# A change to a kernel

A Trainium2 kernel in raw Bass. Each change is traced through the code before it is run; then its result is given, and at the end why.

## The inputs

The reference program's inputs, by name, type and shape:

~~~text
L0_attn_x: float32 [16, 256, 128]
L0_attn_w_q: float32 [16, 128, 64]
L0_attn_w_k: float32 [16, 128, 64]
L0_attn_w_v: float32 [16, 128, 64]
L0_attn_w_o: float32 [1024, 128]
L0_ffn_gate_weight: float32 [8, 128]
L0_ffn_ln_gamma: float32 [128]
L0_ffn_ln_beta: float32 [128]
L0_ffn_wi: float32 [8, 128, 512]
L0_ffn_wo: float32 [8, 512, 128]
L0_ffn_conf_w1: float32 [64, 128]
L0_ffn_conf_b1: float32 [64]
L0_ffn_conf_w2: float32 [1, 64]
L0_ffn_conf_b2: float32 [1]
L0_ffn_comp_w: float32 [1, 128]
L0_ffn_comp_b: float32 [1]
~~~

## The kernel

This version passes the check below. Parts that the changes do not touch are left out, as marked.

~~~python
import numpy as np
import concourse.bass as bass
from concourse import mybir
from contextlib import ExitStack
F32 = mybir.dt.float32
F32R = mybir.dt.float32r
BF16 = mybir.dt.bfloat16
I32 = mybir.dt.int32
ALU = mybir.AluOpType
ACT = mybir.ActivationFunctionType
AX = mybir.AxisListType
P = 128
D = 128
NB, SEQ = 16, 256
NT = NB * SEQ // P
NH, DK = 16, 64
NPAIR = NH // 2
NE, FF = 8, 512
# ... lines 19 to 21 left out
GT = 8
NG = NT // GT
BT = SEQ // P
EPS = 1e-5
SCALE = 1.0 / float(np.sqrt(DK))
NOSLOT = 2 * SLOTS
ROW_RES, ROW_ID, ROW_WT, ROW = D, 2 * D, 2 * D + 1, 2 * D + 2
NOTOK = 2 * NT * P
def macaron_kernel(nc, x, w_qT, w_kT, w_v, w_o, gate, gamma, beta, wi, wo, ident_in, before_in, ebase_in, rev_in,
                   noslot_in, tokid_in, empty_in, out):
    ctx = ExitStack()
    with ctx:
        def sb(name, shape, dt=F32):
            return ctx.enter_context(nc.sbuf_tensor(name, shape, dt))
        def sem(name):
            return ctx.enter_context(nc.semaphore(name))
        X = sb("X", [P, NT, D])
        ident = sb("ident", [P, P])
        before = sb("before", [P, P], BF16)
# ... lines 41 to 47 left out
        gateT = sb("gateT", [P, NE])
        mhalf = sb("mhalf", [P, GT])
        epsc = sb("epsc", [P, GT])
        wqT = sb("wqT", [P, NPAIR, D])
        wkT = sb("wkT", [P, NPAIR, D])
        wv = sb("wv", [P, NH * DK])
        wvh = sb("wvh", [P, NH * DK], F32R)
        wvl = sb("wvl", [P, NH * DK], F32R)
        wos = sb("wos", [P, NPAIR, D])
        ah = sb("ah", [P, NH, D], F32R)
        al = sb("al", [P, NH, D], F32R)
        shared = [sb(f"shared{q}", [P, GT * ROW]) for q in range(NG)]
        class Routing:
            def __init__(self, f, n, ring):
                self.n, self.ring = n, ring
                small = ("mean", "diff", "m2", "var", "vare", "rs", "t1", "t2", "t3", "rs2", "rst", "amul", "lmax",
                         "cmax", "rank", "base", "keep", "den", "rden", "d1", "d2", "d3")
                wide = ("dlt", "exl", "cand", "hotf", "lg", "rkp", "rk", "rsel", "bsel")
# ... lines 66 to 70 left out
                self.tiles["tot"] = [sb(f"r{f}_tot{q}", [P, NE]) for q in range(ring)]
                self.tiles["hot"] = [sb(f"r{f}_hot{q}", [P, n, NE], BF16) for q in range(ring)]
                self.tiles["dest"] = [sb(f"r{f}_dest{q}", [P, n], I32) for q in range(ring)]
                self.tiles["tokT"] = [sb(f"r{f}_tokT{q}", [P, n, P]) for q in range(1)] * ring
                self.tiles["row"] = ([t[:].rearrange("p (n r) -> p n r", r=ROW) for t in shared] if f == 0 else
# ... lines 76 to 79 left out
        rt = [Routing(0, GT, NG), Routing(1, BT, 1)]
# ... lines 81 to 83 left out
        ewo = [sb(f"ewo{e}", [P, NI, D]) for e in range(NE)]
# ... lines 85 to 88 left out
        eres = [sb(f"eres{i}", [P, 2, D]) for i in range(2)]
        c_st = sb("c_st", [P, BT, 6])
        c_mean, c_diff, c_m2, c_var_, c_vare, c_rs, c_mul, c_add = [
            sb(f"c_{k}", [P, BT]) for k in ("mean", "diff", "m2", "var", "vare", "rs", "mul", "add")]
        ya = sb("ya", [P, BT, D])
        x1 = [sb(f"x1{i}", [P, BT, D]) for i in range(2)]
        x1y = [sb(f"x1y{i}", [P, BT, D]) for i in range(2)]
        x2 = sb("x2", [P, BT, D])
        yTh = [sb(f"yTh{i}", [P, SEQ], F32R) for i in range(2)]
        yTl = [sb(f"yTl{i}", [P, SEQ], F32R) for i in range(2)]
        Gh = [sb(f"Gh{i}", [P, 2 * SEQ], F32R) for i in range(2)]
        Gl = [sb(f"Gl{i}", [P, 2 * SEQ], F32R) for i in range(2)]
        V = sb("V", [P, BT, NH * DK])
        mx = [sb(f"mx{i}", [P, 4]) for i in range(4)]
        nbias = [sb(f"nbias{i}", [P, 4]) for i in range(4)]
        sums = [sb(f"sums{i}", [P, 4]) for i in range(4)]
        rsum = [sb(f"rsum{i}", [P, 4]) for i in range(4)]
        prob = [shared[i // 2][:, (i % 2) * 4 * SEQ:(i % 2 + 1) * 4 * SEQ]
                .rearrange("p (c h k) -> p c h k", c=2, h=2) for i in range(4)]
        probT = [[sb(f"probT{i}{h}", [P, 2, SEQ]) for h in range(2)] for i in range(2)]
        zT = [shared[2 + i][:, 0:NPAIR * SEQ].rearrange("p (k q) -> p k q", k=NPAIR) for i in range(2)]
        SC = [[ctx.enter_context(nc.psum_tensor(f"SC{i}{c}", [P, 512], F32)) for c in range(2)] for i in range(2)]
        PT = [ctx.enter_context(nc.psum_tensor(f"PT{h}", [P, 512], F32)) for h in range(2)]
        PJ = ctx.enter_context(nc.psum_tensor("PJ", [P, 512], F32))
        Z = ctx.enter_context(nc.psum_tensor("Z", [P, 512], F32))
        disp = [nc.dram_tensor(f"disp{f}", [SLOTS, ROW], F32, kind="Internal").ap() for f in range(2)]
        x1_dram = nc.dram_tensor("x1_dram", [NT * P, D], F32, kind="Internal").ap()
# ... lines 116 to 120 left out
        R = []
        for f in range(2):
            R.append({k: sem(f"f{f}_{k}") for k in (
                "stats", "var_ready", "rstd_ready", "norm", "y_done", "tok_done", "tT_ps", "tT_ready", "logit_ps",
                "delta_ready", "exl_ready", "hot_ready", "hots", "rank_ps", "seen_done", "final", "dest_ready",
                "pool", "scattered", "first", "x_done", "stored", "logit_read", "rank_read", "aff", "id_set")})
# ... lines 127 to 134 left out
        yT_ps, yT_hi, yT_lo = sem("yT_ps"), sem("yT_hi"), sem("yT_lo")
        g_ps, g_hi, g_lo = sem("g_ps"), sem("g_hi"), sem("g_lo")
        v_ps, v_ready = sem("v_ps"), sem("v_ready")
        scores_ps, max_done, bias_ready = sem("scores_ps"), sem("max_done"), sem("bias_ready")
        exp_done, rsum_ready, prob_ready = sem("exp_done"), sem("rsum_ready"), sem("prob_ready")
        pT_ps, pT_even, pT_odd = sem("pT_ps"), sem("pT_even"), sem("pT_odd")
        z_ps, z_ready = sem("z_ps"), sem("z_ready")
        o_ps, o_added = sem("o_ps"), sem("o_added")
        block = ctx.enter_context(nc.Block())
        ABANK = [SC[1][0], SC[1][1], PT[0], PT[1]]
# ... lines 145 to 151 left out
        def dve_var(dve, stats, chain_sem, mean, diff, m2, vare, var, base, done):
# ... lines 153 to 160 left out
            nc.vector.scalar_tensor_tensor(var, m2, 1.0 / D, diff, ALU.mult, ALU.add).then_inc(chain_sem, 1)
            dve.wait_ge(chain_sem, k + 6)
            nc.vector.tensor_scalar(vare, var, EPS, None, ALU.add).then_inc(done, 1)
        def is_first(i, n=1):
            return isinstance(i, int) and i < n
        def route_stats(dve, f, i, xs):
            r, s, n = rt[f], R[f], rt[f].n
# ... lines 168 to 173 left out
        def route_rstd(pool, f, i):
            r, s, b = rt[f], R[f], i * 4
# ... lines 176 to 186 left out
        def route_norm(dve, f, i, xs, ids):
            r, s, n = rt[f], R[f], rt[f].n
            row = r("row", i)
# ... lines 190 to 194 left out
            nc.vector.scalar_tensor_tensor(cadd[:], rs[:], -0.5, mean[:], ALU.mult, ALU.mult).then_inc(s["aff"], 1)
            dve.wait_ge(s["norm"], i + 1)
            if r.ring == 1 and not is_first(i):
                dve.wait_ge(s["scattered"], i * n * 16)
                dve.wait_ge(s["stored"], i * 16)
            for j in range(n):
                ins = nc.vector.tensor_scalar(row[:, j, 0:D], xs[:, j, :], mean[:, j:j + 1], rst[:, j:j + 1],
                                              ALU.subtract, ALU.mult)
            ins.then_inc(s["tok_done"], 1)
            dve.wait_ge(s["aff"], 2 * i + 2)
            for j in range(n):
                ins = nc.vector.tensor_scalar(row[:, j, ROW_RES:ROW_RES + D], xs[:, j, :], amul[:, j:j + 1],
# ... lines 207 to 218 stand in the diff
            nc.vector.tensor_tensor(r("dlt", i)[:], lg, bc(r("lmax", i)[:], NE), ALU.subtract) \
                .then_inc(s["delta_ready"], 1)
            dve.wait_ge(s["delta_ready"], i + 1)
            nc.vector.scalar_tensor_tensor(cand, r("dlt", i)[:], 0.0, rev[:].unsqueeze(1).to_broadcast([P, n, NE]),
                                           ALU.is_ge, ALU.mult).then_inc(s["hots"], 1)
            dve.wait_ge(s["hots"], b + 2)
            nc.vector.tensor_reduce(r("cmax", i)[:], cand, AX.X, ALU.max).then_inc(s["hots"], 1)
            dve.wait_ge(s["hots"], b + 3)
            nc.vector.tensor_tensor(hotf, cand, bc(r("cmax", i)[:], NE), ALU.is_equal).then_inc(s["hots"], 1)
# ... lines 228 to 241 stand in the diff
            if is_first(i):
                dve.wait_ge(consts, 5)
            else:
                dve.wait_ge(s["seen_done"], i)
            dve.wait_ge(s["rank_read"], i + 1)
            tt(r("rk", i)[:], r("rkp", i)[:], r.seen[:].unsqueeze(1).to_broadcast([P, n, NE]), ALU.add).then_inc(fin, 1)
            dve.wait_ge(fin, b + 3)
            tt(r.seen[:], r("tot", i)[:], r.seen[:], ALU.add).then_inc(s["seen_done"], 1)
            tt(r("rsel", i)[:], r("rk", i)[:], hotf, ALU.mult).then_inc(fin, 1)
            nc.vector.tensor_reduce(r("base", i)[:], r("bsel", i)[:], AX.X, ALU.add).then_inc(fin, 1)
            nc.vector.reciprocal(r("rden", i)[:], r("den", i)[:]).then_inc(fin, 1)
            dve.wait_ge(fin, b + 4)
            nc.vector.tensor_reduce(r("rank", i)[:], r("rsel", i)[:], AX.X, ALU.add).then_inc(fin, 1)
            dve.wait_ge(fin, b + 7)
            ts(r("keep", i)[:], r("rank", i)[:], float(CAP), None, ALU.is_lt).then_inc(fin, 1)
            tt(r("d1", i)[:], r("rank", i)[:], r("base", i)[:], ALU.add).then_inc(fin, 1)
            dve.wait_ge(fin, b + 9)
            tt(r("d2", i)[:], r("d1", i)[:], noslot[:, 0:n], ALU.subtract).then_inc(fin, 1)
            stt(row[:, :, ROW_WT], r("keep", i)[:], 0.5, r("rden", i)[:], ALU.mult, ALU.mult).then_inc(s["id_set"], 1)
            dve.wait_ge(fin, b + 10)
            tt(r("d3", i)[:], r("d2", i)[:], r("keep", i)[:], ALU.mult).then_inc(fin, 1)
            dve.wait_ge(s["id_set"], 2 * i + 2)
            dve.wait_ge(fin, b + 11)
            tt(r("dest", i)[:], r("d3", i)[:], noslot[:, 0:n], ALU.add).then_inc(s["dest_ready"], 1)
        def route_scatter(pool, f, i):
            r, s = rt[f], R[f]
            for j in range(r.n):
                nc.gpsimd.indirect_dma_start(
                    out=disp[f][:, :], out_offset=bass.IndirectOffsetOnAxis(r("dest", i)[:, j:j + 1], 0),
                    in_=r("row", i)[:, j, :], in_offset=None, bounds_check=SLOTS - 1,
                    oob_is_err=False).then_inc(s["scattered"], 16)
        def pe_ranks(f, i, ps):
            r, n = rt[f], rt[f].n
            hot = r("hot", i)
            for j in range(n + 1):
                earlier = list(range(min(j, n)))
                if j < n:
                    ins = nc.tensor.matmul(ps[:, j, :], before[:], hot[:, j, :], start=True, stop=not earlier)
                for k in earlier:
                    ins = nc.tensor.matmul(ps[:, j, :], ones[:], hot[:, k, :], start=j == n and k == 0,
                                           stop=k == earlier[-1])
            return ins
        UPS = [[SC[1][0], SC[1][1]], [PT[0], PT[1]]]
        DNS = [PJ, Z]
# ... lines 286 to 291 left out
        def pe_expert_in(pe, E):
# ... lines 293 to 295 left out
            for c in range(2):
                ins = nc.tensor.transpose(SC[0][E % 2][:, c * P:(c + 1) * P], ein[E % 4][:, c, 0:D], ident[:])
# ... lines 298 to 308 left out
        def pe_expert_down(pe, E):
# ... lines 310 to 312 left out
            for c in range(2):
                for i in range(NI):
                    ins = nc.tensor.matmul(DNS[E % 2][:, c * D:(c + 1) * D], ehT[E % 2][:, i, c * P:(c + 1) * P],
# ... lines 316 to 324 left out
        def dve_expert_in(dve, E):
# ... lines 326 to 328 left out
            nc.vector.tensor_scalar(einT[E % 2][:], SC[0][E % 2][:, 0:CAP], gcol[:], bcol[:],
                                    ALU.mult, ALU.add).then_inc(ein_ready, 1)
        def dve_expert_out(dve, E):
# ... lines 332 to 336 left out
            for c in range(2):
                ins = nc.vector.scalar_tensor_tensor(
                    eres[par][:, c, :], DNS[par][:, c * D:(c + 1) * D], rows[:, c, ROW_WT:ROW_WT + 1],
                    rows[:, c, ROW_RES:ROW_RES + D], ALU.mult, ALU.add)
# ... lines 341 to 348 left out
                    oob_is_err=False).then_inc(eres_out[E % 2], 16)
        def ahead(f, first, second):
            first(NE * f)
            for E in range(NE * f, NE * f + NE):
                if E + 1 < NE * f + NE:
                    first(E + 1)
                second(E)
        def sp_experts(sp, f):
            sp.wait_ge(R[f]["scattered"], NT * 16)
            for E in range(NE * f, NE * f + NE):
                sp_rows(sp, E)
# ... lines 360 to 369 stand in the diff
            return b * NPAIR + p
        def run(eng, batch):
            batch(0, 0)
            batch(1, 1)
            with eng.Fori(1, NB // 2 - 1) as k:
                batch(2 * k, 0)
                batch(2 * k + 1, 1)
            batch(NB - 2, 0)
            batch(NB - 1, 1)
            batch(NB, 0)
            batch(NB + 1, 1)
        def seq(b):
            return slice(BT * b, BT * b + BT) if isinstance(b, int) else bass.ds(BT * b, BT)
        def back(b, p, k):
            return (b, p - k) if p >= k else (b - 1, p - k + NPAIR)
        def fwd(b, p):
            return (b, p + 1) if p + 1 < NPAIR else (b + 1, 0)
        @block.sync
        def _(sp):
# ... lines 389 to 399 left out
            sp.dma_start(wos[:], w_o.rearrange("(a p) d -> p a d", p=P)).then_inc(watt_in, 16)
# ... lines 401 to 403 left out
            for g in range(NG):
                sp.wait_ge(R[0]["x_done"], g + 1)
                sp.dma_start(x1t[:, g * GT:(g + 1) * GT, :], rt[0]("row", g)[:, :, ROW_RES:ROW_RES + D]) \
                    .then_inc(R[0]["stored"], 16)
# ... lines 408 to 415 left out
            def batch(b, par):
                if valid(b + 2):
                    load_x1(b + 2, par)
                if valid(b - 1):
                    sp.wait_ge(R[1]["x_done"], b)
                    sp.dma_start(ot[:, seq(b - 1), :], rt[1]("row", 0)[:, :, ROW_RES:ROW_RES + D]) \
                        .then_inc(R[1]["stored"], 16)
# ... lines 423 to 428 left out
            sp.wait_ge(R[1]["stored"], 16 * NB)
        @block.gpsimd
        def _(pool):
# ... lines 432 to 434 left out
            nc.gpsimd.memset(rt[0].seen[:], 0.0).then_inc(consts, 1)
            nc.gpsimd.memset(rt[1].seen[:], 0.0).then_inc(consts, 1)
            pool.wait_ge(consts, 5)
            def scatter(g):
                pool.wait_ge(R[0]["dest_ready"], g + 1)
# ... lines 440 to 448 left out
            nc.gpsimd.tensor_tensor(wvl[:], wv[:], wvh[:].bitcast(F32), ALU.subtract).then_inc(wv_lo, 1)
            pool.wait_ge(R[0]["stored"], 16 * NG)
# ... lines 451 to 453 left out
            def prep_rstd(b):
                pool.wait_ge(c_var, b + 1)
                nc.gpsimd.tensor_tensor(c_rs[:], c_vare[:], mhalf[:, 0:BT], ALU.pow).then_inc(c_rstd, 1)
            def batch(b, par):
                for p in range(NPAIR):
                    pb, pp = back(b, p, 1)
                    if p == 4 and valid(b - 2):
                        pool.wait_ge(R[1]["dest_ready"], b - 1)
                    if valid(pb):
                        pool.wait_ge(rsum_ready, at(pb, pp) + 1)
                        q = pp % 4
                        v = prob[q][:].rearrange("p c h k -> p (c h) k")
                        nc.gpsimd.tensor_tensor(v, v, bc(rsum[q][:], SEQ), ALU.mult).then_inc(prob_ready, 1)
                    if p == 1 and valid(b + 1):
                        prep_rstd(b + 1)
                    if p == 4 and valid(b - 2):
                        route_scatter(pool, 1, 0)
                    if p == 4 and valid(b - 1):
# ... lines 472 to 474 left out
            pool.wait_ge(R[1]["stored"], 16 * NB)
# ... lines 476 to 478 left out
        def _(act):
            for tile, source in ((ident, ident_in), (tri_f, before_in), (tokid, tokid_in), (gcol, gamma), (bcol, beta),
                                 (gateT, gate), (rev, rev_in), (ebase, ebase_in), (noslot, noslot_in)):
# ... lines 482 to 485 left out
            def route_tT(f, i, banks, width):
                r, s = rt[f], R[f]
                for k, bank in enumerate(banks):
                    act.wait_ge(s["tT_ps"], len(banks) * i + k + 1)
                    nc.scalar.activation(r("tokT", i)[:].rearrange("p n q -> p (n q)")[:, k * width:(k + 1) * width],
                                         bank[:, 0:width], ACT.Identity, bias=bcol[:], scale=gcol[:]) \
                        .then_inc(s["tT_ready"], 1)
            def route_exp(f, i):
                r, s = rt[f], R[f]
                act.wait_ge(s["delta_ready"], i + 1)
                nc.scalar.activation(r("exl", i)[:], r("dlt", i)[:], ACT.Exp).then_inc(s["exl_ready"], 1)
            for g in range(NG):
                route_tT(0, g, [SC[0][0], SC[0][1]], 512)
                route_exp(0, g)
            act.wait_ge(watt_in, 64)
            nc.scalar.activation(wvh[:], wv[:], ACT.Copy).then_inc(wv_hi, 1)
            for q in range(4):
                act.wait_ge(a_ps, q + 1)
                nc.scalar.activation(heads4(ah, q), four(ABANK[q]), ACT.Copy).then_inc(a_hi, 1)
            for E in range(NE):
# ... lines 506 to 522 stand in the diff
                        zpar = par if p >= 4 else 1 - par
# ... lines 524 to 541 stand in the diff
                        if not (isinstance(tb, int) and at(tb, tp) < 2):
# ... lines 543 to 560 stand in the diff
            g_hi_part(0, 0)
            run(act, batch)
            for E in range(NE, 2 * NE):
                act_expert(act, E)
        @block.vector
        def _(dve):
            logits8 = PJ[:, 0:GT * NE].rearrange("p (n e) -> p n e", e=NE)
            ranks8 = Z[:, 0:(GT + 1) * NE].rearrange("p (n e) -> p n e", e=NE)
            def stats(g):
                dve.wait_ge(x_in[g], 16)
                route_stats(dve, 0, g, X[:, g * GT:(g + 1) * GT, :])
# ... lines 572 to 580 stand in the diff
            stats(1)
            for stage, g in ((norm, 0), (stats, 2), (pick, 0), (norm, 1), (final, 0), (stats, 3), (pick, 1), (norm, 2),
                             (final, 1), (pick, 2), (norm, 3), (final, 2), (pick, 3), (final, 3)):
                stage(g)
            for q in range(4):
                dve.wait_ge(a_hi, q + 1)
                nc.vector.tensor_tensor(heads4(al, q), four(ABANK[q]), heads4(ah, q).bitcast(F32),
                                        ALU.subtract).then_inc(a_lo, 1)
            ahead(0, lambda E: dve_expert_in(dve, E), lambda E: dve_expert_out(dve, E))
            def prep_stats(b, par):
                dve.wait_ge(x1_in[par], 8 * (b - par) + 16)
                for j in range(BT):
# ... lines 593 to 597 left out
            def prep_norm(b, par):
                dve.wait_ge(c_rstd, b + 1)
                nc.vector.tensor_scalar(c_mul[:], c_rs[:], 1.0, None, ALU.add).then_inc(c_aff, 1)
                nc.vector.scalar_tensor_tensor(c_add[:], c_rs[:], -1.0, c_mean[:], ALU.mult, ALU.mult) \
                    .then_inc(c_aff, 1)
                if not is_first(b):
                    dve.wait_ge(yT_ps, b)
                for j in range(BT):
                    ins = nc.vector.tensor_scalar(ya[:, j, :], x1[par][:, j, :], c_mean[:, j:j + 1],
                                                  c_rs[:, j:j + 1], ALU.subtract, ALU.mult)
                ins.then_inc(ya_ready, 1)
            def prep_x1y(b, par):
                dve.wait_ge(c_aff, 2 * b + 2)
                for j in range(BT):
                    ins = nc.vector.tensor_scalar(x1y[par][:, j, :], x1[par][:, j, :], c_mul[:, j:j + 1],
                                                  c_add[:, j:j + 1], ALU.mult, ALU.add)
# ... lines 614 to 620 stand in the diff
                nc.vector.tensor_tensor(Gl[p % 2][:], PJ[:], Gh[p % 2][:].bitcast(F32), ALU.subtract) \
                    .then_inc(g_lo, 1)
            def batch(b, par):
                for p in range(NPAIR):
                    nb, np_ = fwd(b, p)
                    if valid(nb):
                        g_lo_part(nb, np_)
                    if valid(b):
                        g = at(b, p)
                        for c in range(2):
                            dve.wait_ge(scores_ps, 2 * g + c + 1)
                            ins = nc.vector.tensor_reduce(
                                mx[p % 4][:, 2 * c:2 * c + 2],
                                SC[p % 2][c][:].rearrange("p (h k) -> p h k", h=2), AX.X, ALU.max)
                        ins.then_inc(max_done, 1)
                        dve.wait_ge(max_done, g + 1)
                        nc.vector.tensor_scalar(nbias[p % 4][:], mx[p % 4][:], -SCALE, None,
                                                ALU.mult).then_inc(bias_ready, 1)
                    pb, pp = back(b, p, 1)
                    if valid(pb):
                        dve.wait_ge(exp_done, 2 * at(pb, pp) + 2)
                        if not (isinstance(pb, int) and at(pb, pp) < 4):
# ... lines 643 to 657 stand in the diff
                        if not (isinstance(tb, int) and at(tb, tp) < 2):
                            dve.wait_ge(z_ps, at(tb, tp) - 1)
                        nc.vector.tensor_copy(probT[tp % 2][1][:].rearrange("p j q -> p (j q)"),
# ... lines 661 to 675 stand in the diff
            prep_lo(0, 0)
            g_lo_part(0, 0)
            run(dve, batch)
            ahead(1, lambda E: dve_expert_in(dve, E), lambda E: dve_expert_out(dve, E))
        @block.tensor
        def _(pe):
            pe.wait_ge(const_in, 144)
            pe.wait_ge(consts, 5)
            pe.wait_ge(before_ready, 1)
            r, s = rt[0], R[0]
            for g in range(NG):
                pe.wait_ge(s["tok_done"], g + 1)
                if g:
                    pe.wait_ge(s["tT_ready"], 2 * g)
                for j in range(GT):
                    ins = nc.tensor.transpose(SC[0][j // 4][:, (j % 4) * P:(j % 4 + 1) * P],
                                              r("row", g)[:, j, 0:D], ident[:])
                    if j % 4 == 3:
                        ins.then_inc(s["tT_ps"], 1)
                pe.wait_ge(s["tT_ready"], 2 * g + 2)
                if g:
                    pe.wait_ge(s["logit_read"], g)
                for j in range(GT):
                    ins = nc.tensor.matmul(PJ[:, j * NE:(j + 1) * NE], r("tokT", g)[:, j, :], gateT[:],
                                           start=True, stop=True)
                ins.then_inc(s["logit_ps"], 1)
                pe.wait_ge(s["hot_ready"], g + 1)
                if g:
                    pe.wait_ge(s["rank_read"], g)
                pe_ranks(0, g, Z[:, 0:(GT + 1) * NE].rearrange("p (n e) -> p n e", e=NE)).then_inc(s["rank_ps"], 1)
            pe.wait_ge(watt_in, 64)
            for q in range(4):
                for k in range(4):
                    h = 8 * (q // 2) + 2 * k + q % 2
                    half = slice(DK * (h % 2), DK * (h % 2) + DK)
                    ins = nc.tensor.matmul(ABANK[q][:, k * D:(k + 1) * D], wqT[half, h // 2, :],
                                           wkT[half, h // 2, :], start=True, stop=True)
                ins.then_inc(a_ps, 1)
            pe.wait_ge(a_lo, 4)
            pe.wait_ge(R[0]["rank_read"], NG)
# ... lines 716 to 719 left out
            def take(b, kind, u, db):
                if last[0] is not None:
                    k, lu, ldb = last[0]
                    s, per = PJ_READ[k]
                    pe.wait_ge(s, per * (b + ldb) + lu + 1)
                last[0] = (kind, u, db)
            def pe_yT(b, par):
                pe.wait_ge(ya_ready, b + 1)
                for j in range(BT):
                    ins = nc.tensor.transpose(PJ[:, j * P:(j + 1) * P], ya[:, j, :], ident[:])
                ins.then_inc(yT_ps, 1)
            def pe_g(b, p, par):
                if p == 0:
                    pe.wait_ge(yT_lo, b + 1)
                for h in range(2):
                    hh = 2 * p + h
                    o = PJ[:, h * SEQ:(h + 1) * SEQ]
                    nc.tensor.matmul(o, ah[:, hh, :], yTh[par][:], start=True, stop=False)
                    nc.tensor.matmul(o, al[:, hh, :], yTh[par][:], start=False, stop=False)
                    ins = nc.tensor.matmul(o, ah[:, hh, :], yTl[par][:], start=False, stop=True)
                ins.then_inc(g_ps, 1)
            def pe_transpose_probs(b, p, h):
                tb, tp = back(b, p, 2)
                if valid(tb):
                    g = at(tb, tp)
                    if h == 0:
                        pe.wait_ge(prob_ready, g + 1)
                    if not (isinstance(tb, int) and g < 1):
                        pe.wait_ge([pT_even, pT_odd][h], g)
                    for j in range(2):
                        for c in range(2):
                            ins = nc.tensor.transpose(
# ... lines 752 to 757 stand in the diff
                    if valid(nb):
                        take(b, "g", np_, 0 if p + 1 < NPAIR else 1)
                        pe_g(nb, np_, par if p + 1 < NPAIR else 1 - par)
                    if valid(b):
                        g = at(b, p)
                        pe.wait_ge(g_lo, g + 1)
# ... lines 764 to 769 stand in the diff
                                nc.tensor.matmul(o, Gh[p % 2][:, q], yTh[par][:], start=True, stop=False)
                                nc.tensor.matmul(o, Gh[p % 2][:, q], yTl[par][:], start=False, stop=False)
# ... lines 772 to 828 stand in the diff
                                    Z[DK * h:DK * h + DK, 0:SEQ], V[:, j, (2 * zp + h) * DK:(2 * zp + h + 1) * DK],
                                    probT[zp % 2][h][:, j, :], start=j == 0, stop=j == 1)
                        ins.then_inc(z_ps, 1)
                k, u, db = last[0]
                last[0] = (k, u, db - 1)
            take(0, "yT", 0, 0)
            pe_yT(0, 0)
            take(0, "g", 0, 0)
            pe_g(0, 0, 0)
            run(pe, batch)
            pe.wait_ge(R[1]["rank_read"], NB)
            ahead(1, lambda E: (pe_expert_in(pe, E), pe_expert_up(pe, E)), lambda E: pe_expert_down(pe, E))
_INS = ["x", "w_qT", "w_kT", "w_v", "w_o", "gate", "gamma", "beta", "wi", "wo", "ident", "before", "ebase", "rev",
        "noslot", "tokid", "empty"]
def kernel(**inputs):
# ... lines 844 to 847 left out
    data = {
        "x": a["L0_attn_x"],
        "w_qT": a["L0_attn_w_q"].transpose(0, 2, 1).reshape(NH * DK, D),
        "w_kT": a["L0_attn_w_k"].transpose(0, 2, 1).reshape(NH * DK, D),
        "w_v": a["L0_attn_w_v"].transpose(1, 0, 2).reshape(D, NH * DK),
        "w_o": a["L0_attn_w_o"],
        "gate": a["L0_ffn_gate_weight"].T,
        "gamma": a["L0_ffn_ln_gamma"].reshape(D, 1),
        "beta": a["L0_ffn_ln_beta"].reshape(D, 1),
        "wi": a["L0_ffn_wi"],
        "wo": a["L0_ffn_wo"],
        "ident": np.eye(P, dtype=np.float32),
# ... lines 860 to 869 left out
    for name in _INS:
        v = np.ascontiguousarray(data[name])
        arrays[f"in_{name}_dram"] = v
        args.append(nc.dram_tensor(f"in_{name}_dram", v.shape, mybir.dt.from_np(v.dtype), kind="ExternalInput").ap())
    out = nc.dram_tensor("out_0_dram", (NB, SEQ, D), F32, kind="ExternalOutput").ap()
# ... lines 875 to 877 left out
~~~

## The check

Each version is built for the chip and then run in the instruction-level simulator with its race detector on. The run must end, and the outputs must be finite and agree with the reference within bounds. A version can fail by a data race, a semaphore race, a deadlock, NaN or inf, wrong values, a read of memory that it has not written, or a refusal by the build. The simulator fills memory that was never written with NaN and refuses most reads of bytes that still belong to an earlier tile. The race detector takes semaphore waits and drains, with what follows from them, as order. Queue order serves between TensorE's matmuls and transposes, except in the row-tile case below; on another engine it does not order a compute instruction's write after an earlier compute instruction's read, whatever the distance. It also counts as data races, when nothing orders them, two engines on one PSUM bank and 32-partition quadrant, reads included; two matmuls from different row tiles of one tiling mode into one bank and quadrant; and two Pool instructions in which different Q7 cores both read or both write the same 16 partitions, the cores being counted from each operand's start partition. A wait on an engine's compute instruction covers its earlier compute instructions. Most reads of SBUF or PSUM bytes last written under another tensor's name are refused, padding included.

## Change 1, to the kernel above

~~~diff
--- before.py
+++ after.py
@@ -207,12 +207,13 @@
                                               cadd[:, j:j + 1], ALU.mult, ALU.add)
             ins.then_inc(s["x_done"], 1)
             nc.vector.tensor_copy(row[:, :, ROW_ID], ids).then_inc(s["id_set"], 1)
-        def route_pick(dve, f, i, logits):
+        def read_logits(dve, f, i, logits):
+            dve.wait_ge(R[f]["logit_ps"], i + 1)
+            nc.vector.tensor_copy(rt[f]("lg", i)[:], logits).then_inc(R[f]["logit_read"], 1)
+        def route_pick(dve, f, i):
             r, s, n = rt[f], R[f], rt[f].n
             b = i * 4
             lg, cand, hotf = r("lg", i)[:], r("cand", i)[:], r("hotf", i)[:]
-            dve.wait_ge(s["logit_ps"], i + 1)
-            nc.vector.tensor_copy(lg, logits).then_inc(s["logit_read"], 1)
             dve.wait_ge(s["logit_read"], i + 1)
             nc.vector.tensor_reduce(r("lmax", i)[:], lg, AX.X, ALU.max).then_inc(s["hots"], 1)
             dve.wait_ge(s["hots"], b + 1)
@@ -228,14 +229,16 @@
             dve.wait_ge(s["hots"], b + 4)
             nc.vector.tensor_copy(r("hot", i)[:], hotf).then_inc(s["hot_ready"], 1)
         N_FINAL = 11
-        def route_final(dve, f, i, ranks):
+        def read_ranks(dve, f, i, ranks):
+            r, n = rt[f], rt[f].n
+            dve.wait_ge(R[f]["rank_ps"], i + 1)
+            nc.vector.tensor_copy(r("rkp", i)[:], ranks[:, 0:n, :])
+            nc.vector.tensor_copy(r("tot", i)[:], ranks[:, n, :]).then_inc(R[f]["rank_read"], 1)
+        def route_final(dve, f, i):
             r, s, n = rt[f], R[f], rt[f].n
             b = i * N_FINAL
             fin, hotf, row = s["final"], r("hotf", i)[:], r("row", i)
             tt, ts, stt = nc.vector.tensor_tensor, nc.vector.tensor_scalar, nc.vector.scalar_tensor_tensor
-            dve.wait_ge(s["rank_ps"], i + 1)
-            nc.vector.tensor_copy(r("rkp", i)[:], ranks[:, 0:n, :])
-            nc.vector.tensor_copy(r("tot", i)[:], ranks[:, n, :]).then_inc(s["rank_read"], 1)
             tt(r("bsel", i)[:], hotf, ebase[:].unsqueeze(1).to_broadcast([P, n, NE]), ALU.mult).then_inc(fin, 1)
             dve.wait_ge(s["exl_ready"], i + 1)
             nc.vector.tensor_reduce(r("den", i)[:], r("exl", i)[:], AX.X, ALU.add).then_inc(fin, 1)
@@ -360,10 +363,12 @@
         x1t = x1_dram.rearrange("(t p) d -> p t d", p=P)
         xt = x.rearrange("b (t p) d -> p (b t) d", p=P)
         ot = out.rearrange("b (t p) d -> p (b t) d", p=P)
-        EXTRA = {0: [("v", 0, 0)], 1: [("v", 1, 0)], 2: [("rank", 0, -2)], 3: [("o", 0, -1)],
-                 4: [("v", 2, 0), ("yT", 0, 1)], 5: [("v", 3, 0)], 6: [("tT", 0, -1)], 7: [("logit", 0, -1)]}
-        PJ_READ = {"g": (g_lo, NPAIR), "v": (v_ready, 4), "rank": (R[1]["rank_read"], 1), "o": (o_added, 1),
-                   "yT": (yT_lo, 1), "tT": (R[1]["tT_ready"], 1), "logit": (R[1]["logit_read"], 1)}
+        NV = 4 * BT
+        VPS = Z[:, SEQ:2 * SEQ]
+        HALF = PJ[:, 0:SEQ]
+        MIDDLE = {2: ("rank", -2), 3: ("o", -1), 4: ("yT", 1), 6: ("tT", -1), 7: ("logit", -1)}
+        PJ_READ = {"g": (g_lo, NPAIR), "rank": (R[1]["rank_read"], 1), "o": (o_added, 1), "yT": (yT_lo, 1),
+                   "tT": (R[1]["tT_ready"], 1), "logit": (R[1]["logit_read"], 1)}
         def valid(b):
             return not isinstance(b, int) or 0 <= b < NB
         def at(b, p):
@@ -506,17 +511,21 @@
                 act_expert(act, E)
             def prep_hi(b, par):
                 act.wait_ge(yT_ps, b + 1)
-                nc.scalar.activation(yTh[par][:], PJ[:, 0:SEQ], ACT.Copy).then_inc(yT_hi, 1)
+                nc.scalar.activation(yTh[par][:], HALF, ACT.Copy).then_inc(yT_hi, 1)
             def g_hi_part(b, p):
                 act.wait_ge(g_ps, at(b, p) + 1)
                 if not (isinstance(b, int) and at(b, p) < 2):
                     act.wait_ge(scores_ps, 2 * at(b, p) - 2)
                 nc.scalar.activation(Gh[p % 2][:], PJ[:], ACT.Copy).then_inc(g_hi, 1)
+            def exps(p, c):
+                for h in range(2):
+                    k = 2 * c + h
+                    ins = nc.scalar.activation(
+                        prob[p % 4][:, c, h, :], SC[p % 2][c][:, h * SEQ:(h + 1) * SEQ], ACT.Exp,
+                        bias=nbias[p % 4][:, k:k + 1], scale=SCALE, accum_out=sums[p % 4][:, k:k + 1])
+                ins.then_inc(exp_done, 1)
             def batch(b, par):
                 for p in range(NPAIR):
-                    nb, np_ = fwd(b, p)
-                    if valid(nb):
-                        g_hi_part(nb, np_)
                     zb, zp = back(b, p, 4)
                     if valid(zb):
                         act.wait_ge(z_ps, at(zb, zp) + 1)
@@ -524,18 +533,21 @@
                         if not is_first(zb, 2):
                             act.wait_ge(o_ps, zb - 1)
                         nc.scalar.activation(zT[zpar][:, zp, :], Z[:, 0:SEQ], ACT.Copy).then_inc(z_ready, 1)
+                    nb, np_ = fwd(b, p)
+                    if valid(nb):
+                        g_hi_part(nb, np_)
                     pb, pp = back(b, p, 1)
                     if valid(pb):
                         act.wait_ge(bias_ready, at(pb, pp) + 1)
                         if not (isinstance(pb, int) and at(pb, pp) < 4):
                             act.wait_ge(pT_ps, 2 * at(pb, pp) - 6)
-                        for c in range(2):
-                            for h in range(2):
-                                k = 2 * c + h
-                                ins = nc.scalar.activation(
-                                    prob[pp % 4][:, c, h, :], SC[pp % 2][c][:, h * SEQ:(h + 1) * SEQ], ACT.Exp,
-                                    bias=nbias[pp % 4][:, k:k + 1], scale=SCALE, accum_out=sums[pp % 4][:, k:k + 1])
-                            ins.then_inc(exp_done, 1)
+                        exps(pp, 0)
+                    if valid(b):
+                        act.wait_ge(v_ps, NV * b + p + 1)
+                        nc.scalar.activation(V[:, p % BT, (p // BT) * SEQ:(p // BT + 1) * SEQ], VPS,
+                                             ACT.Copy).then_inc(v_ready, 1)
+                    if valid(pb):
+                        exps(pp, 1)
                     tb, tp = back(b, p, 2)
                     if valid(tb):
                         act.wait_ge(pT_ps, 2 * at(tb, tp) + 1)
@@ -543,18 +555,10 @@
                             act.wait_ge(z_ps, at(tb, tp) - 1)
                         nc.scalar.activation(probT[tp % 2][0][:].rearrange("p j q -> p (j q)"), PT[0][:],
                                              ACT.Copy).then_inc(pT_even, 1)
-                    for kind, u, db in EXTRA[p]:
-                        tb = b + db
-                        if not valid(tb):
-                            continue
-                        if kind == "v":
-                            act.wait_ge(v_ps, 4 * tb + u + 1)
-                            nc.scalar.activation(V[:, u % 2, (u // 2) * 512:(u // 2 + 1) * 512], PJ[:],
-                                                 ACT.Copy).then_inc(v_ready, 1)
-                        elif kind == "yT":
-                            prep_hi(tb, 1 - par)
-                        elif kind == "tT":
-                            route_tT(1, tb, [PJ], SEQ)
+                    if p == 4 and valid(b + 1):
+                        prep_hi(b + 1, 1 - par)
+                    if p == 6 and valid(b - 1):
+                        route_tT(1, b - 1, [HALF], SEQ)
                     if p == 0 and valid(b - 2):
                         route_exp(1, b - 2)
             prep_hi(0, 0)
@@ -572,9 +576,11 @@
             def norm(g):
                 route_norm(dve, 0, g, X[:, g * GT:(g + 1) * GT, :], tokid[:, g * GT:(g + 1) * GT])
             def pick(g):
-                route_pick(dve, 0, g, logits8)
+                read_logits(dve, 0, g, logits8)
+                route_pick(dve, 0, g)
             def final(g):
-                route_final(dve, 0, g, ranks8)
+                read_ranks(dve, 0, g, ranks8)
+                route_final(dve, 0, g)
             stats(0)
             dve.wait_ge(const_in, 144)
             nc.vector.tensor_copy(before[:], tri_f[:]).then_inc(before_ready, 1)
@@ -614,7 +620,7 @@
                 ins.then_inc(x_plus_ya, 1)
             def prep_lo(b, par):
                 dve.wait_ge(yT_hi, b + 1)
-                nc.vector.tensor_tensor(yTl[par][:], PJ[:, 0:SEQ], yTh[par][:].bitcast(F32),
+                nc.vector.tensor_tensor(yTl[par][:], HALF, yTh[par][:].bitcast(F32),
                                         ALU.subtract).then_inc(yT_lo, 1)
             def g_lo_part(b, p):
                 dve.wait_ge(g_hi, at(b, p) + 1)
@@ -643,15 +649,15 @@
                             dve.wait_ge(prob_ready, at(pb, pp) - 3)
                         nc.vector.reciprocal(rsum[pp % 4][:], sums[pp % 4][:]).then_inc(rsum_ready, 1)
                     if p == 2 and valid(b - 2):
-                        route_final(dve, 1, b - 2, PJ[:, 0:(BT + 1) * NE].rearrange("p (n e) -> p n e", e=NE))
+                        read_ranks(dve, 1, b - 2, PJ[:, 0:(BT + 1) * NE].rearrange("p (n e) -> p n e", e=NE))
                     if p == 3 and valid(b - 1):
                         dve.wait_ge(o_ps, b)
-                        nc.vector.tensor_tensor(x2[:], PJ[:, 0:BT * D].rearrange("p (t d) -> p t d", d=D),
+                        nc.vector.tensor_tensor(x2[:], HALF.rearrange("p (t d) -> p t d", d=D),
                                                 x1y[1 - par][:], ALU.add).then_inc(o_added, 1)
                     if p == 4 and valid(b + 1):
                         prep_lo(b + 1, 1 - par)
                     if p == 7 and valid(b - 1):
-                        route_pick(dve, 1, b - 1, PJ[:, 0:BT * NE].rearrange("p (n e) -> p n e", e=NE))
+                        read_logits(dve, 1, b - 1, PJ[:, 0:BT * NE].rearrange("p (n e) -> p n e", e=NE))
                     tb, tp = back(b, p, 2)
                     if valid(tb):
                         dve.wait_ge(pT_ps, 2 * at(tb, tp) + 2)
@@ -661,15 +667,19 @@
                                               PT[1][:]).then_inc(pT_odd, 1)
                     if p == 0 and valid(b + 1):
                         prep_stats(b + 1, 1 - par)
+                    if p == 2 and valid(b + 1):
+                        prep_norm(b + 1, 1 - par)
+                    if p == 2 and valid(b - 2):
+                        route_final(dve, 1, b - 2)
                     if p == 3 and valid(b - 1):
                         dve.wait_ge(o_added, b)
                         route_stats(dve, 1, b - 1, x2)
-                    if p == 2 and valid(b + 1):
-                        prep_norm(b + 1, 1 - par)
                     if p == 4 and valid(b + 1):
                         prep_x1y(b + 1, 1 - par)
                     if p == 5 and valid(b - 1):
                         route_norm(dve, 1, b - 1, x2, tokid[:, seq(b - 1)])
+                    if p == 7 and valid(b - 1):
+                        route_pick(dve, 1, b - 1)
             prep_stats(0, 0)
             prep_norm(0, 0)
             prep_x1y(0, 0)
@@ -752,6 +762,49 @@
                                 PT[h][:, j * SEQ + c * P:j * SEQ + (c + 1) * P],
                                 prob[tp % 4][:, c, h, j * P:(j + 1) * P], ident[:])
                     ins.then_inc(pT_ps, 1)
+            def pe_v(b, par, p):
+                zb, zp = back(b, p, 4)
+                if valid(zb):
+                    pe.wait_ge(z_ready, at(zb, zp) + 1)
+                part = slice((p // BT) * SEQ, (p // BT + 1) * SEQ)
+                t = slice((p % BT) * P, (p % BT + 1) * P)
+                nc.tensor.matmul(VPS, yTh[par][:, t], wvh[:, part], start=True, stop=False)
+                nc.tensor.matmul(VPS, yTh[par][:, t], wvl[:, part], start=False, stop=False)
+                nc.tensor.matmul(VPS, yTl[par][:, t], wvh[:, part], start=False, stop=True).then_inc(v_ps, 1)
+            def middle(b, par, p):
+                kind, db = MIDDLE[p]
+                tb = b + db
+                if not valid(tb):
+                    return
+                if kind == "yT":
+                    take(b, kind, 0, db)
+                    pe_yT(tb, 1 - par)
+                elif kind == "o":
+                    pe.wait_ge(z_ready, at(tb, NPAIR - 1) + 1)
+                    take(b, kind, 0, db)
+                    for c in range(BT):
+                        for k in range(NPAIR):
+                            ins = nc.tensor.matmul(PJ[:, c * D:(c + 1) * D], zT[1 - par][:, k, c * P:(c + 1) * P],
+                                                   wos[:, k, :], start=k == 0, stop=k == NPAIR - 1)
+                    ins.then_inc(o_ps, 1)
+                elif kind == "tT":
+                    pe.wait_ge(R[1]["tok_done"], tb + 1)
+                    take(b, kind, 0, db)
+                    for j in range(BT):
+                        ins = nc.tensor.transpose(PJ[:, j * P:(j + 1) * P], rt[1]("row", 0)[:, j, 0:D], ident[:])
+                    ins.then_inc(R[1]["tT_ps"], 1)
+                elif kind == "logit":
+                    pe.wait_ge(R[1]["tT_ready"], tb + 1)
+                    take(b, kind, 0, db)
+                    for j in range(BT):
+                        ins = nc.tensor.matmul(PJ[:, j * NE:(j + 1) * NE], rt[1]("tokT", 0)[:, j, :], gateT[:],
+                                               start=True, stop=True)
+                    ins.then_inc(R[1]["logit_ps"], 1)
+                elif kind == "rank":
+                    pe.wait_ge(R[1]["hot_ready"], tb + 1)
+                    take(b, kind, 0, db)
+                    pe_ranks(1, 0, PJ[:, 0:(BT + 1) * NE].rearrange("p (n e) -> p n e", e=NE)) \
+                        .then_inc(R[1]["rank_ps"], 1)
             def batch(b, par):
                 for p in range(NPAIR):
                     nb, np_ = fwd(b, p)
@@ -764,6 +817,8 @@
                         if not (isinstance(b, int) and g < 2):
                             pe.wait_ge(exp_done, 2 * g - 2)
                         for c in range(2):
+                            if c == 1:
+                                pe_v(b, par, p)
                             for h in range(2):
                                 o = SC[p % 2][c][:, h * SEQ:(h + 1) * SEQ]
                                 q = slice(h * SEQ + c * P, h * SEQ + (c + 1) * P)
@@ -772,57 +827,19 @@
                                 ins = nc.tensor.matmul(o, Gl[p % 2][:, q], yTh[par][:], start=False, stop=True)
                             ins.then_inc(scores_ps, 1)
                     pe_transpose_probs(b, p, 0)
-                    for kind, u, db in EXTRA[p]:
-                        tb = b + db
-                        if not valid(tb):
-                            continue
-                        if kind == "v":
-                            take(b, kind, u, db)
-                            half = slice((u // 2) * 512, (u // 2 + 1) * 512)
-                            t = slice((u % 2) * P, (u % 2 + 1) * P)
-                            nc.tensor.matmul(PJ[:], yTh[par][:, t], wvh[:, half], start=True, stop=False)
-                            nc.tensor.matmul(PJ[:], yTh[par][:, t], wvl[:, half], start=False, stop=False)
-                            nc.tensor.matmul(PJ[:], yTl[par][:, t], wvh[:, half], start=False,
-                                             stop=True).then_inc(v_ps, 1)
-                        elif kind == "yT":
-                            take(b, kind, u, db)
-                            pe_yT(tb, 1 - par)
-                        elif kind == "o":
-                            pe.wait_ge(z_ready, at(tb, NPAIR - 1) + 1)
-                            take(b, kind, u, db)
-                            for c in range(BT):
-                                for k in range(NPAIR):
-                                    ins = nc.tensor.matmul(PJ[:, c * D:(c + 1) * D],
-                                                           zT[1 - par][:, k, c * P:(c + 1) * P], wos[:, k, :],
-                                                           start=k == 0, stop=k == NPAIR - 1)
-                            ins.then_inc(o_ps, 1)
-                        elif kind == "tT":
-                            pe.wait_ge(R[1]["tok_done"], tb + 1)
-                            take(b, kind, u, db)
-                            for j in range(BT):
-                                ins = nc.tensor.transpose(PJ[:, j * P:(j + 1) * P], rt[1]("row", 0)[:, j, 0:D], ident[:])
-                            ins.then_inc(R[1]["tT_ps"], 1)
-                        elif kind == "logit":
-                            pe.wait_ge(R[1]["tT_ready"], tb + 1)
-                            take(b, kind, u, db)
-                            for j in range(BT):
-                                ins = nc.tensor.matmul(PJ[:, j * NE:(j + 1) * NE], rt[1]("tokT", 0)[:, j, :], gateT[:],
-                                                       start=True, stop=True)
-                            ins.then_inc(R[1]["logit_ps"], 1)
-                        elif kind == "rank":
-                            pe.wait_ge(R[1]["hot_ready"], tb + 1)
-                            take(b, kind, u, db)
-                            pe_ranks(1, 0, PJ[:, 0:(BT + 1) * NE].rearrange("p (n e) -> p n e", e=NE)) \
-                                .then_inc(R[1]["rank_ps"], 1)
+                    if p in MIDDLE:
+                        middle(b, par, p)
                     pe_transpose_probs(b, p, 1)
                     zb, zp = back(b, p, 3)
                     if valid(zb):
                         g = at(zb, zp)
                         pe.wait_ge(pT_even, g + 1)
                         pe.wait_ge(pT_odd, g + 1)
-                        pe.wait_ge(v_ready, 4 * zb + (2 if zp < 4 else 4))
-                        if not (isinstance(zb, int) and g < 1):
+                        pe.wait_ge(v_ready, NV * zb + BT * (zp // 2 + 1))
+                        if not valid(b) and zp + zb:
                             pe.wait_ge(z_ready, g)
+                        if valid(b):
+                            pe.wait_ge(v_ready, NV * b + p + 1)
                         for j in range(2):
                             for h in range(2):
                                 ins = nc.tensor.matmul(
~~~

### Trace

1. Hunks in order.
 - `read_logits` is split from `route_pick`, and `read_ranks` from `route_final`. They touch lg, rkp, tot, `logit_read` and `rank_read`.
 - `EXTRA` is replaced by `MIDDLE`. New names are `NV = 4 * BT` = 8, `VPS = Z[:, SEQ:2 * SEQ]` (upper half of bank Z) and `HALF = PJ[:, 0:SEQ]`; "v" leaves `PJ_READ`.
 - ACT: `exps(p, c)`; the z copy now precedes `g_hi_part`; a V copy from VPS on every p sits between the two `exps`; prep_hi and route_tT come from plain ifs.
 - DVE: pick and final call the read part first; the batch reads PJ early and runs route_final (p=2) and route_pick (p=7) late.
 - PE: `pe_v` between the two score halves, `middle`, and new waits before the z matmuls.

2. Routing split. `route_pick` still waits `logit_read` i+1 before `lmax`. `route_final` still waits `rank_read` i+1 before `rk`, and tot is read after that. In the batch, read_ranks and route_final both stand at p=2, with exl_ready coming from `route_exp(1, b-2)` on ACT at p=0. hot for b-2 is made at (b-1, 7), before PE asks for it at (b, 2). lg's next write is a batch later, after the `delta_ready` wait that covers its reads. No stale use follows.

3. V shapes. The copy for p writes `V[:, p % BT, (p // BT) * SEQ:...]`: p=0 gives j 0, columns 0:256; p=1 gives j 1, columns 0:256; p=7 gives j 1, columns 768:1024. PE uses the same t and part, so all 2 x 1024 columns are produced. z for pair zp reads columns from 2·zp·64, in chunk zp // 2, and waits `NV * zb + BT * (zp // 2 + 1)`: zp=0 needs 2, zp=7 needs 8. The counts match.

4. Can the single V be overwritten while z of the previous batch reads it? At (b, 0) ACT writes chunk 0, last read by z of (b-1, 1). ACT has just waited `z_ps` for back 4, which is (b-1, 4). At (b, 6) chunk 3 is written, last read by (b-1, 7), and the wait then covers (b, 2). From batch 1 on, the z_ps wait leads every write.

5. PJ and take. `MIDDLE` keeps one user per p. At p=4 yT gives yT_lo b+2, which prep_lo(b+1) supplies. At p=7 logit stays last as -1 and becomes -2 for the next batch, so (b+1, 0) waits logit_read ≥ b, which read_logits(b-1) supplies. For b=0 the p=7 middle is invalid and last is ("g", 0, 1), becoming 0. The batch-1 state equals the loop-end state. PJ stays guarded.

6. Deadlock? PE at p issues pe_g(next), scores c=0, v, scores c=1, transposes, z. ACT at p needs z_ps of back 4 (PE at p-1), g_ps(next), bias_ready of back 1 (DVE at p-1), then v_ps of p. PE's z waits `v_ready, NV * b + p + 1`, which ACT reaches without needing PE's z of p. DVE at p wants both exps of back 1, the second of which follows v_ps of p on ACT, and v comes before scores c=1 on PE. `o` at p=3 needs z_ready of (b-1, 7), which ACT copies first at (b, 3). No cycle appears.

7. Bank Z, steady state. `pe_v` waits `z_ready, at(zb, zp) + 1` for back 4, the z written at p-1. For the z matmuls, `v_ready, NV * b + p + 1` comes first, so ACT's V read is over before PE touches Z's other half. The V group ends with stop=True before a z start=True clears the bank's bits, so no partial sum is lost. At b=16 `not valid(b)` gives the z_ready wait. Phase-0 experts also use Z, but g_lo 1 is produced by DVE after its expert_out calls, and PE waits for it at p=0. These close.

8. Bank Z, first trips. What orders pe_v of p=1 after ACT's V copy of p=0, both on VPS? The v_ready wait of step 7 lies inside `if valid(zb)` with `zb, zp = back(b, p, 3)`. At b=0: p=0 gives (-1, 5), p=1 gives (-1, 6), p=2 gives (-1, 7), all invalid, so none of the three waits v_ready. Inside pe_v, back(0, 1, 4) = (-1, 5) is invalid as well, so no z_ready wait.

9. Other PE waits up to pe_v at (0, 1). `take(0, "g", 2, 0)` waits for the last user ("g", 1, 0): g_lo ≥ 2. `pe.wait_ge(g_lo, g + 1)` with g=1 is also 2. `exp_done` is skipped by `if not (isinstance(b, int) and g < 2)`. p=0 is not in `MIDDLE`, and the probability transposes of back 2 are invalid. So g_lo=2 is the newest fact PE holds.

10. Does g_lo=2 imply the V copy? It comes from DVE `g_lo_part(0, 1)` at DVE's p=0, which waits g_hi 2. ACT's p=0 order is `g_hi_part(0, 1)`, then the copy waiting `v_ps` 1. So g_hi 2 is signalled before the V copy, and nothing after the copy reaches PE. ACT's read of VPS for p=0 and PE's matmul with start=True into VPS for p=1 are unordered, on the same bytes, bank and quadrants.

11. Are neighbours equally open? At p=2, g=2 waits exp_done ≥ 2. That needs `exps(0, 1)` in ACT's p=1, which follows the V copy of p=1 on ACT, and a wait on an ACT instruction covers its earlier ones. At p=3 exp_done ≥ 4 does the same. At b=1, p=0 the previous z wait covered v_ready. Only the pair p=0/p=1 of batch 0 is exposed. The old code put v in PJ, where `take` waited v_ready; that wait went with the removed block.

12. In time, PE runs scores c=1, pe_g and scores c=0 in between, so values may well come out right. The Trainium skill's PSUM page says the chip does not arbitrate two engines on one bank and quadrant and asks for a semaphore guard. The check counts accesses that no wait orders, so the missing order at (0, 1) should be reported whatever the timing. No build refusal or hang was found ahead of it. The forecast is a data race on Z between ACT's V copy and PE's next V matmul.

Verdict before the run: it fails with a data race (chance of passing: 6 in 100).

### Result

The version failed with a data race.

~~~text
PsumBankConflict: PSUM bank conflict (core 0): PE WRITE(Z) and the earlier Activation READ(Z) both use PSUM bank 7, partitions 0-31, and nothing orders them: the earlier instruction is Activation instruction #47 and engine PE is only synchronized with Activation instructions through #46.
Prior Instruction I-851 : ACT Activation wait:S[v_ps]>=1 out=[dt.float32@V_set:[[2048, 128], [1, 256]]] in=[dt.float32@Z_set+256:[[512, 128], [1, 256]], 0, 1, 0] func=ActivationFunctionType.Copy  update:S[v_ready]++1
Current Instruction I-4430 :  PE Matmult out=[dt.float32@Z_set+256:[[512, 128], [1, 256]]] in=[dt.float32r@wvh_set:[[1024, 128], [1, 256]], dt.float32r@yTh0_set+128:[[256, 128], [1, 128]]] start_tensor_calc=True stop_tensor_calc=False tile_size=(128, 128) tile_position=(0, 0) 
  F
~~~

## Trying a fix

Step 8 already found it, with steps 9 and 10. I-851 is the V copy at (0, 0), Activation #47, `v_ready` 1; I-4430 is the second `pe_v` matmul group. Bank 7 is Z, and PE is synchronized only through #46. A wait for that copy has to precede I-4430.

~~~diff
--- before.py
+++ after.py
@@ -767,4 +767,6 @@
                 if valid(zb):
                     pe.wait_ge(z_ready, at(zb, zp) + 1)
+                elif p:
+                    pe.wait_ge(v_ready, NV * b + p)
                 part = slice((p // BT) * SEQ, (p // BT + 1) * SEQ)
                 t = slice((p % BT) * P, (p % BT + 1) * P)
~~~

The new branch runs only in batch 0 at p = 1 to 3 and waits for `v_ready` 1, 2 and 3, one per earlier copy. ACT reaches each copy from work PE issued before the wait, so no cycle should arise. From p = 4 the `z_ready` wait and the `v_ready` wait before the z matmuls guard Z. The remaining risk is a second fault in the moved routing parts or left-out lines; none is apparent, so passing is likely. Chance of passing: 88 in 100.

The patched version passed the check.

The pass confirms that order before the V matmuls of batch 0 was all the check lacked; the patched version was not run on a chip. The patch cures the fault. Only the wait at p=1 adds order: at p=2 and p=3 the `exp_done` waits already cover the earlier copies. It gives up that one overlap of ACT's copy with PE's next V matmul, and keeps the rest of the change.

## Why change 1 failed

The deciding rule is the check's own: two engines on one PSUM bank and quadrant need order. Before the change V stood in PJ, where `take` waited `v_ready` before the next user. The skill's PSUM page says the hardware does not arbitrate, so an actual overlap would raise an error and could corrupt the read. Whether timing makes the two overlap on a chip was not run.

The trace in hindsight. The forecast was right. Step 8 decided it, by running back(b, p, 3) and back(b, p, 4) for the first trips; steps 9 and 10 then showed that nothing else PE had waited on covers the copy. Step 11's claim that only p=0/p=1 of batch 0 is exposed holds on recounting, though the pass does not test it for p=2 and p=3, since the patch waits there too. Step 12's timing remark stays not run. No second fault was named, and none showed in the patched version.

To carry over. When a PSUM user moves out of a bank with a shared hand-over into another bank, run the pipeline's first trips by hand: a wait inside an `if valid(...)` for an earlier stage vanishes there, while the write it guarded remains.
